# A change to a kernel

A Trainium2 kernel in Tile. Each change is traced through the code before it is run; then its result is given, and at the end why.

## The inputs

From the reference program:

~~~python
kernel_name = 'mk_adaln_ffn_d1_seqx_r4_7b7b92'
~~~

The reference program's inputs, by name, type and shape:

~~~text
x: float32 [8, 256, 1024]
itok_B_3_7: int32 [8]
L0_cond_weight: float32 [8, 1024, 1024]
L0_ffn_base_W: float32 [1024, 1024]
L0_ffn_base_b: float32 [1024]
L0_ffn_router_W: float32 [15, 1024]
L0_ffn_router_b: float32 [15]
L0_ffn_A: float32 [8, 16, 1024]
L0_ffn_B: float32 [8, 1024, 16]
L0_ffn_expert_map: int32 [15]
~~~

## The kernel

This version passes the check below.

~~~python
from contextlib import ExitStack
import concourse.bass as bass
import concourse.tile as tile
from concourse import mybir
from concourse._compat import with_exitstack
from concourse.bass import ds, ts
from concourse.masks import make_identity
F32 = mybir.dt.float32
I32 = mybir.dt.int32
AF = mybir.ActivationFunctionType
ALU = mybir.AluOpType
AX = mybir.AxisListType
SCALING = 32.0 / 16.0
@with_exitstack
def kernel_body(
    ctx: ExitStack,
    tc: tile.TileContext,
    xq: bass.AP,
    xr: bass.AP,
    ids: bass.AP,
    wq: bass.AP,
    bq: bass.AP,
    base_b: bass.AP,
    ar: bass.AP,
    router_b: bass.AP,
    bT: bass.AP,
    emap: bass.AP,
    outq: bass.AP,
):
    nc = tc.nc
    P = 128
    B = ids.shape[1]
    S = 256
    KC = 8
    KH = 4
    OH = 512
    NA = wq.shape[0]
    N = emap.shape[1]
    ER = bT.shape[0]
    E = (N + 1) // 2
    R = ER // E
    GB = 4
    NTT = S // P
    assert ER == P and E == 8 and B % GB == 0
    const = ctx.enter_context(tc.tile_pool(name="const", bufs=1))
    ypool = ctx.enter_context(tc.tile_pool(name="y", bufs=1))
    wpool = ctx.enter_context(tc.tile_pool(name="w", bufs=8))
    dram = ctx.enter_context(
        tc.tile_pool(name="scratch", bufs=1, space=bass.MemoryType.DRAM)
    )
    NS = 4
    left_raw = dram.tile([7, P, NS, 4 * P], F32, name="left_raw")
    left_sum = dram.tile([7, P, NS, 3 * P], F32, name="left_sum")
    ids_sb = const.tile([1, B], I32, name="ids_sb")
    nc.sync.dma_start(ids_sb, ids)
    rb = const.tile([P, N], F32, name="rb")
    nc.scalar.dma_start(rb, router_b.to_broadcast([P, N]))
    em_i = const.tile([P, N], I32, name="em_i")
    nc.scalar.dma_start(em_i, emap.to_broadcast([P, N]))
    bb = const.tile([P, KC], F32, name="bb")
    nc.scalar.dma_start(bb, base_b)
    ys = [
        ypool.tile([P, 2, 2, 2, 2, 2, S], F32, name=f"y{g}") for g in range(B // GB)
    ]
    hwTs = [const.tile([P, 2, 2, S], F32, name=f"hwT{g}") for g in range(B // GB)]
    up = const.tile([P, 3, 2, S], F32, name="up")
    upd = const.tile([P, 3, S], F32, name="upd")
    def weigh(b, route, ident, ar_sb, rpool, ps_h, ps_t):
        y = ys[b // GB]
        th, bi = b % GB // 2, b % 2
        h = rpool.tile([P, NTT, ER], F32, name="h")
        lg = rpool.tile([P, NTT, N], F32, name="lg")
        for j in range(NTT):
            ph = ps_h.tile([P, ER + N], F32, name="ph")
            for k in range(KC):
                nc.tensor.matmul(
                    ph,
                    lhsT=y[:, k // KH, th, k % KH // 2, bi, k % 2, ts(j, P)],
                    rhs=ar_sb[:, k, :],
                    start=(k == 0),
                    stop=(k == KC - 1),
                )
            nc.scalar.copy(h[:, j, :], ph[:, :ER])
            nc.vector.tensor_add(lg[:, j, :], ph[:, ER:], rb)
        mx = rpool.tile([P, NTT], F32, name="mx")
        nc.vector.tensor_reduce(mx, lg, AX.X, ALU.max)
        nc.vector.tensor_sub(lg, lg, mx.unsqueeze(2).to_broadcast([P, NTT, N]))
        ex = rpool.tile([P, NTT, N], F32, name="ex")
        nc.scalar.activation(ex, lg, AF.Exp)
        den = rpool.tile([P, NTT], F32, name="den")
        nc.vector.tensor_reduce(den, ex, AX.X, ALU.add)
        rden = rpool.tile([P, NTT], F32, name="rden")
        nc.vector.reciprocal(rden, den)
        pr = rpool.tile([P, NTT, N], F32, name="pr")
        nc.vector.tensor_mul(pr, ex, rden.unsqueeze(2).to_broadcast([P, NTT, N]))
        top = rpool.tile([P, NTT, 8], F32, name="top")
        rest = rpool.tile([P, NTT, N], F32, name="rest")
        for j in range(NTT):
            nc.vector.max(out=top[:, j, :], in_=pr[:, j, :])
            nc.vector.match_replace(
                out=rest[:, j, :],
                in_to_replace=top[:, j, :],
                in_values=pr[:, j, :],
                imm_value=0.0,
            )
        kept = rpool.tile([P, NTT, N], F32, name="kept")
        nc.vector.tensor_sub(kept, pr, rest)
        w = rpool.tile([P, NTT, E], F32, name="w")
        for j in range(NTT):
            kr = rpool.tile([P, E, N], F32, name="kr")
            nc.vector.tensor_mul(
                kr, route, kept[:, j, :].unsqueeze(1).to_broadcast([P, E, N])
            )
            nc.vector.tensor_reduce(w[:, j, :], kr, AX.X, ALU.add)
        hw = rpool.tile([P, NTT, ER], F32, name="hw")
        nc.vector.tensor_mul(
            hw.rearrange("p j (e r) -> p (j e) r", r=R),
            h.rearrange("p j (e r) -> p (j e) r", r=R),
            w.rearrange("p j e -> p (j e)").unsqueeze(2).to_broadcast([P, NTT * E, R]),
        )
        pt = ps_t.tile([P, S], F32, name="pt")
        for j in range(NTT):
            nc.tensor.transpose(pt[:, ts(j, P)], hw[:, j, :], ident)
        nc.vector.tensor_copy(hwTs[b // GB][:, th, bi, :], pt)
    with ExitStack() as phase:
        cpool = phase.enter_context(tc.tile_pool(name="c1", bufs=1))
        xpool = phase.enter_context(tc.tile_pool(name="x", bufs=2))
        tpool = phase.enter_context(tc.tile_pool(name="t", bufs=2))
        rpool = phase.enter_context(tc.tile_pool(name="route", bufs=2))
        mpool = phase.enter_context(tc.tile_pool(name="m", bufs=1))
        ps = phase.enter_context(
            tc.tile_pool(name="ps", bufs=2, space=bass.MemoryType.PSUM)
        )
        ps_h = phase.enter_context(
            tc.tile_pool(name="ps_h", bufs=1, space=bass.MemoryType.PSUM)
        )
        ps_t = phase.enter_context(
            tc.tile_pool(name="ps_t", bufs=1, space=bass.MemoryType.PSUM)
        )
        ident = cpool.tile([P, P], F32, name="ident")
        make_identity(nc, ident)
        em_f = cpool.tile([P, N], F32, name="em_f")
        nc.vector.tensor_copy(em_f, em_i)
        route = cpool.tile([P, E, N], F32, name="route")
        for e in range(E):
            nc.vector.tensor_scalar(
                route[:, e, :], em_f, float(e), SCALING, ALU.is_equal, ALU.mult
            )
        ar_sb = cpool.tile([P, KC, ER + N], F32, name="ar_sb")
        def block(acc, left, right, first, k_outer=False):
            order = [(m, k) for m in range(KH) for k in range(KH)]
            if k_outer:
                order.sort(key=lambda mk: mk[1])
            for n, (m, k) in enumerate(order):
                nc.tensor.matmul(
                    acc[:, m // 2, m % 2, :],
                    lhsT=left[:, k, ts(m, P)],
                    rhs=right[:, k, :],
                    start=(first and n == 0),
                    stop=(k == KH - 1),
                    skip_group_check=True,
                )
        spare = ys[-1].rearrange("p a b c d e t -> p (a b c d e t)")
        raw = spare[:, : 28 * P].rearrange("p (l q o) -> p l q o", l=7, q=4)
        summed = spare[:, 28 * P : 49 * P].rearrange("p (l q o) -> p l q o", l=7, q=3)
        def prepare(n):
            nc.sync.dma_start(spare[:, : 16 * P], bq[n])
            add, sub = nc.vector.tensor_add, nc.vector.tensor_sub
            add(raw[:, 4], raw[:, 3], raw[:, 2])
            sub(raw[:, 5], raw[:, 4], raw[:, 0])
            sub(raw[:, 3], raw[:, 0], raw[:, 3])
            sub(raw[:, 6], raw[:, 1], raw[:, 5])
            add(summed[:, :, 0], raw[:, :, 2], raw[:, :, 3])
            sub(summed[:, :, 1], summed[:, :, 0], raw[:, :, 0])
            sub(raw[:, :, 2], raw[:, :, 0], raw[:, :, 2])
            sub(summed[:, :, 2], raw[:, :, 1], summed[:, :, 1])
            for t, u in ((left_raw, raw), (left_sum, summed)):
                nc.sync.dma_start(
                    t[:, :, n].rearrange("l p f -> p l f"),
                    u.rearrange("p l q o -> p l (q o)"),
                )
        for b in range(B):
            x = xpool.tile([P, 2, 2, KH, P], F32, name="x")
            q = {n: wpool.tile([P, KH, OH], F32, name="wt") for n in ("a11", "a12", "a22", "a21")}
            def load_x(i, j):
                nc.sync.dma_start(
                    x[:, i, j].rearrange("p k t -> p (k t)"),
                    xq[b, :, ts(2 * i + j, KH * P)],
                )
            def load_w(name, i, parts=1):
                t, w = q[name].rearrange("p k o -> p (k o)"), KH * OH // parts
                for n in range(parts):
                    nc.sync.dma_start(
                        t[:, ts(n, w)],
                        wq[ds(adapter, 1), i, :, ts(n, w)].rearrange("e p f -> p (e f)"),
                    )
            if b == 0:
                load_x(0, 0)
            else:
                nc.sync.dma_start(x.rearrange("p i j k t -> p (i j k t)"), xq[b])
            adapter = nc.sync.value_load(ids_sb[0:1, b : b + 1], min_val=0, max_val=NA - 1)
            if b == 0:
                load_w("a11", 0, 4)
                load_x(1, 0)
                load_w("a12", 1, 4)
                load_x(0, 1)
                load_x(1, 1)
                load_w("a22", 3)
                load_w("a21", 2)
            else:
                load_w("a11", 0)
                load_w("a12", 1)
                load_w("a22", 3)
                load_w("a21", 2)
            if b == 0:
                nc.sync.dma_start(ar_sb.rearrange("p k n -> p (k n)"), ar)
                nc.sync.dma_start(up[:, :2].rearrange("p h q o -> p (h q o)"), bT)
                nc.vector.tensor_sub(up[:, 2], up[:, 0], up[:, 1])
                nc.vector.tensor_sub(upd, up[:, :, 0], up[:, :, 1])
            b11, b12, b21, b22 = x[:, 0, 0], x[:, 0, 1], x[:, 1, 0], x[:, 1, 1]
            t1 = tpool.tile([P, KH, P], F32, name="t1")
            nc.vector.tensor_sub(t1, b12, b11)
            t2 = tpool.tile([P, KH, P], F32, name="t2")
            nc.vector.tensor_sub(t2, b22, t1)
            t4 = tpool.tile([P, KH, P], F32, name="t4")
            nc.vector.tensor_sub(t4, b21, t2)
            nc.vector.tensor_sub(b12, b22, b12)
            a11, a12, a21, a22 = q["a11"], q["a12"], q["a21"], q["a22"]
            s1 = wpool.tile([P, KH, OH], F32, name="wt")
            nc.vector.tensor_add(s1, a21, a22)
            s2 = wpool.tile([P, KH, OH], F32, name="wt")
            nc.vector.tensor_sub(s2, s1, a11)
            nc.vector.tensor_sub(a21, a11, a21)
            s4 = wpool.tile([P, KH, OH], F32, name="wt")
            nc.vector.tensor_sub(s4, a12, s2)
            def out(oh, th):
                return ys[b // GB][:, oh, b % GB // 2, :, b % 2, :, ts(th, P)]
            pa = ps.tile([P, 2, 2, P], F32, name="pa")
            pb = ps.tile([P, 2, 2, P], F32, name="pb")
            pc = ps.tile([P, 2, 2, P], F32, name="pc")
            m1 = mpool.tile([P, 2, 2, P], F32, name="m1")
            u2 = mpool.tile([P, 2, 2, P], F32, name="u2")
            m5 = mpool.tile([P, 2, 2, P], F32, name="m5")
            block(pa, a11, b11, True, b == 0)
            nc.scalar.copy(m1, pa)
            block(pb, a12, b21, True, b == 0)
            nc.vector.tensor_add(out(0, 0), pb, m1)
            if b == 0:
                pd = ps.tile([P, 2, 2, P], F32, name="pb")
                block(pd, a22, t4, True)
                nc.scalar.copy(out(1, 0), pd)
            block(pc, s1, t1, True)
            nc.scalar.copy(m5, pc)
            block(pa, s2, t2, False)
            nc.scalar.copy(u2, pa)
            block(pc, s4, b22, False)
            nc.vector.tensor_add(out(0, 1), pc, u2)
            block(pa, a21, b12, False)
            nc.vector.tensor_add(out(1, 1), pa, m5)
            if b > 0:
                weigh(b - 1, route, ident, ar_sb, rpool, ps_h, ps_t)
            if b == 0:
                nc.vector.tensor_add(out(1, 0), pa, out(1, 0))
            else:
                block(pa, a22, t4, False)
                nc.scalar.copy(out(1, 0), pa)
            if b < NS:
                prepare(b)
        weigh(B - 1, route, ident, ar_sb, rpool, ps_h, ps_t)
    with ExitStack() as phase:
        tpool = phase.enter_context(tc.tile_pool(name="t2", bufs=1))
        lpool = phase.enter_context(tc.tile_pool(name="l2", bufs=8))
        mpool = phase.enter_context(tc.tile_pool(name="m2", bufs=1))
        qpool = phase.enter_context(tc.tile_pool(name="q2", bufs=6))
        xpool = phase.enter_context(tc.tile_pool(name="x2", bufs=3))
        ps = phase.enter_context(
            tc.tile_pool(name="ps", bufs=2, space=bass.MemoryType.PSUM)
        )
        def block(acc, left, right, first, up=None, hw=None):
            for mi in range(2):
                for k in range(2):
                    nc.tensor.matmul(
                        acc[:, mi, :],
                        lhsT=left[:, 2 * k + mi, :],
                        rhs=right[:, k, :],
                        start=(first and mi == 0 and k == 0),
                        stop=(up is None and k == 1),
                        skip_group_check=True,
                    )
                if up is not None:
                    nc.tensor.matmul(
                        acc[:, mi, :],
                        lhsT=up[:, ts(mi, P)],
                        rhs=hw,
                        start=False,
                        stop=True,
                        skip_group_check=True,
                    )
        def product(left, right, base, into, u=None, hw=None):
            ra = wpool.tile([P, NS, 4 * P], F32, name="wt")
            nc.sync.dma_start(
                ra.rearrange("p s f -> p (s f)"), left_raw[left].rearrange("p s f -> p (s f)")
            )
            su = wpool.tile([P, NS, 3 * P], F32, name="wt")
            nc.sync.dma_start(
                su.rearrange("p s f -> p (s f)"), left_sum[left].rearrange("p s f -> p (s f)")
            )
            a11, a12, s3, a22 = (ra[:, :, ts(n, P)] for n in range(4))
            s1, s2, s4 = (su[:, :, ts(n, P)] for n in range(3))
            b11, b12, b21, b22 = right[:, 0, 0], right[:, 0, 1], right[:, 1, 0], right[:, 1, 1]
            def minus(x, y):
                t = lpool.tile([P, 2, S], F32, name="lt")
                nc.vector.tensor_sub(t, x, y)
                return t
            t1 = minus(b12, b11)
            t2 = minus(b22, t1)
            t3 = minus(b22, b12)
            t4 = minus(b21, t2)
            def take(dst, acc, i, j):
                if base is None:
                    nc.scalar.copy(dst, acc)
                else:
                    nc.vector.tensor_add(dst, acc, base(i, j))
            def term(i, j):
                if u is None:
                    return ()
                if (i, j) == (0, 1):
                    return upd[:, u, :], hw[:, 1, :]
                return up[:, u, i, :], hw[:, j, :]
            pa = ps.tile([P, 2, S], F32, name="pa")
            pb = ps.tile([P, 2, S], F32, name="pb")
            pc = ps.tile([P, 2, S], F32, name="pc")
            c11, c12, c21, c22 = into(0, 0), into(0, 1), into(1, 0), into(1, 1)
            block(pa, a11, b11, True)
            take(c11, pa, 0, 0)
            block(pc, s1, t1, True, *term(1, 1))
            take(c22, pc, 1, 1)
            block(pa, s2, t2, False)
            take(c12, pa, 0, 1)
            block(pb, a12, b21, True, *term(0, 0))
            nc.vector.tensor_add(c11, pb, c11)
            yield 0, 0, c11
            block(pa, s3, t3, False)
            nc.vector.tensor_add(c22, pa, c22)
            yield 1, 1, c22
            block(pc, s4, b22, False, *term(0, 1))
            nc.vector.tensor_add(c12, pc, c12)
            yield 0, 1, c12
            block(pa, a22, t4, False, *term(1, 0))
            take(c21, pa, 1, 0)
            yield 1, 0, c21
        def fresh(i, j):
            return qpool.tile([P, 2, S], F32, name="q")
        for g in range(B // GB):
            y, hw = ys[g], hwTs[g]
            def finish(oh, th, i, j, q):
                n = ((g * 2 + oh) * 2 + th) * 4 + 2 * i + j
                xt = xpool.tile([P, 2, S], F32, name="xt")
                nc.sync.dma_start(xt.rearrange("p m t -> p (m t)"), xr[n])
                for mi in range(2):
                    c = oh * KH + 2 * i + mi
                    nc.vector.scalar_tensor_tensor(
                        q[:, mi], xt[:, mi], bb[:, c : c + 1], q[:, mi], ALU.add, ALU.add
                    )
                nc.sync.dma_start(outq[n], q.rearrange("p m t -> p (m t)"))
            def flat(t):
                return t.rearrange("p i j k o -> p (i j k o)")
            b11, b12, b21, b22 = y[:, 0, 0], y[:, 0, 1], y[:, 1, 0], y[:, 1, 1]
            u = mpool.tile([P, 2, 2, 2, S], F32, name="u")
            v = mpool.tile([P, 2, 2, 2, S], F32, name="v")
            def at(t):
                return lambda i, j: t[:, i, j]
            for _ in product(0, b11, None, at(u)):
                pass
            for r in product(1, b21, at(u), fresh, 0, hw[:, 0]):
                finish(0, 0, *r)
            nc.vector.tensor_sub(flat(b11), flat(b12), flat(b11))
            t2 = tpool.tile([P, 2, 2, 2, S], F32, name="t2")
            nc.vector.tensor_sub(flat(t2), flat(b22), flat(b11))
            for _ in product(5, t2, at(u), at(u)):
                pass
            for _ in product(4, b11, at(u), at(v), 1, hw[:, 1]):
                pass
            for r in product(6, b22, at(v), fresh, 2, hw[:, 1]):
                finish(0, 1, *r)
            nc.vector.tensor_sub(flat(b12), flat(b22), flat(b12))
            for i, j, q in product(3, b12, None, fresh):
                nc.vector.tensor_add(u[:, i, j], u[:, i, j], q)
                nc.vector.tensor_add(q, v[:, i, j], q)
                finish(1, 1, i, j, q)
            nc.vector.tensor_sub(flat(b21), flat(b21), flat(t2))
            for r in product(2, b21, at(u), fresh, 1, hw[:, 0]):
                finish(1, 0, *r)
def kernel(**inputs):
    import numpy as _np
    import concourse.bacc as _bacc
    import concourse.tile as _tile
    from concourse import mybir as _mybir
    from concourse.bass_utils import run_bass_kernel_spmd as _run
    a = {name: _np.asarray(v) for name, v in inputs.items()}
    x = a["x"]
    nb, ns, d = x.shape
    down = a["L0_ffn_A"].reshape(-1, d)
    up = a["L0_ffn_B"].transpose(0, 2, 1).reshape(-1, d)
    both = _np.concatenate([down, a["L0_ffn_router_W"]], axis=0).T
    def quarters(w):
        w = w.reshape(-1, 2, d // 2, 2, d // 256, 128).transpose(0, 1, 3, 5, 4, 2)
        return w.reshape(-1, 4, 128, d // 256 * (d // 2))
    base = a["L0_ffn_base_W"].reshape(2, 2, 2, 128, 2, 2, 2, 128)
    base = base.transpose(6, 2, 7, 0, 4, 1, 5, 3).reshape(4, 128, 4, -1)
    base = base[:, :, [0, 1, 3, 2]]
    laid = {
        "xq": x.reshape(nb, 2, 128, 2, d // 256, 128)
        .transpose(0, 5, 3, 1, 4, 2)
        .reshape(nb, 128, -1),
        "xr": x.reshape(nb // 4, 2, 2, ns, 2, 2, 2, 128)
        .transpose(0, 4, 1, 5, 2, 7, 6, 3)
        .reshape(nb // 4 * 16, 128, -1),
        "ids": a["itok_B_3_7"].reshape(1, nb),
        "wq": quarters(a["L0_cond_weight"]),
        "bq": base.reshape(4, 128, -1),
        "base_b": a["L0_ffn_base_b"].reshape(d // 128, 128).T,
        "ar": both.reshape(d // 128, 128, -1).transpose(1, 0, 2).reshape(128, -1),
        "router_b": a["L0_ffn_router_b"].reshape(1, -1),
        "bT": up,
        "emap": a["L0_ffn_expert_map"].reshape(1, -1),
    }
    nc = _bacc.Bacc("TRN2", target_bir_lowering=False, num_devices=1)
    arrays, args = {}, []
    for name, v in laid.items():
        v = _np.ascontiguousarray(v)
        arrays[f"in_{name}_dram"] = v
        args.append(
            nc.dram_tensor(
                f"in_{name}_dram", v.shape, _mybir.dt.from_np(v.dtype), kind="ExternalInput"
            ).ap()
        )
    shape = laid["xr"].shape
    args.append(nc.dram_tensor("out_0_dram", shape, F32, kind="ExternalOutput").ap())
    with _tile.TileContext(nc) as tc:
        kernel_body(tc, *args)
    r = _run(nc, [arrays], core_ids=[0])
    got = r.results[0]["out_0_dram"]
    got = got.reshape(nb // 4, 2, 2, 2, 2, 128, 2, ns).transpose(0, 2, 4, 7, 1, 3, 6, 5)
    return _np.ascontiguousarray(got).reshape(nb, ns, d)
~~~

## The check

Each version is built for the chip and then run in the instruction-level simulator with its race detector on. The run must end, and the outputs must be finite and agree with the reference within bounds. A version can fail by a data race, a semaphore race, a deadlock, NaN or inf, wrong values, a read of memory that it has not written, or a refusal by the build. The simulator fills memory that was never written with NaN and refuses most reads of bytes that still belong to an earlier tile. Tile gives a tile its slot at its first write; tiles of one tag take their slots in the order in which the code first writes them, while other ready work may be reordered; a deadlock over slots is found when the kernel is built. The race detector takes semaphore waits and drains, with what follows from them, as order. Queue order serves between TensorE's matmuls and transposes, except in the row-tile case below; on another engine it does not order a compute instruction's write after an earlier compute instruction's read, whatever the distance. It also counts as data races, when nothing orders them, two engines on one PSUM bank and 32-partition quadrant, reads included; two matmuls from different row tiles of one tiling mode into one bank and quadrant; and two Pool instructions in which different Q7 cores both read or both write the same 16 partitions, the cores being counted from each operand's start partition. A wait on an engine's compute instruction covers its earlier compute instructions. Most reads of SBUF or PSUM bytes last written under another tensor's name are refused, padding included.

## Change 1, to the kernel above

~~~diff
--- before.py
+++ after.py
@@ -65,7 +65,7 @@
     hwTs = [const.tile([P, 2, 2, S], F32, name=f"hwT{g}") for g in range(B // GB)]
     up = const.tile([P, 3, 2, S], F32, name="up")
     upd = const.tile([P, 3, S], F32, name="upd")
-    def weigh(b, route, ident, ar_sb, rpool, ps_h, ps_t):
+    def project(b, ar_sb, rpool, ps_h):
         y = ys[b // GB]
         th, bi = b % GB // 2, b % 2
         h = rpool.tile([P, NTT, ER], F32, name="h")
@@ -87,6 +87,8 @@
         nc.vector.tensor_sub(lg, lg, mx.unsqueeze(2).to_broadcast([P, NTT, N]))
         ex = rpool.tile([P, NTT, N], F32, name="ex")
         nc.scalar.activation(ex, lg, AF.Exp)
+        return h, ex
+    def weigh(h, ex, route, rpool):
         den = rpool.tile([P, NTT], F32, name="den")
         nc.vector.tensor_reduce(den, ex, AX.X, ALU.add)
         rden = rpool.tile([P, NTT], F32, name="rden")
@@ -97,6 +99,7 @@
         rest = rpool.tile([P, NTT, N], F32, name="rest")
         for j in range(NTT):
             nc.vector.max(out=top[:, j, :], in_=pr[:, j, :])
+        for j in range(NTT):
             nc.vector.match_replace(
                 out=rest[:, j, :],
                 in_to_replace=top[:, j, :],
@@ -118,16 +121,19 @@
             h.rearrange("p j (e r) -> p (j e) r", r=R),
             w.rearrange("p j e -> p (j e)").unsqueeze(2).to_broadcast([P, NTT * E, R]),
         )
+        return hw
+    def turn(b, hw, ident, ps_t):
         pt = ps_t.tile([P, S], F32, name="pt")
         for j in range(NTT):
             nc.tensor.transpose(pt[:, ts(j, P)], hw[:, j, :], ident)
-        nc.vector.tensor_copy(hwTs[b // GB][:, th, bi, :], pt)
+        nc.scalar.copy(hwTs[b // GB][:, b % GB // 2, b % 2, :], pt)
     with ExitStack() as phase:
         cpool = phase.enter_context(tc.tile_pool(name="c1", bufs=1))
         xpool = phase.enter_context(tc.tile_pool(name="x", bufs=2))
         tpool = phase.enter_context(tc.tile_pool(name="t", bufs=2))
         rpool = phase.enter_context(tc.tile_pool(name="route", bufs=2))
         mpool = phase.enter_context(tc.tile_pool(name="m", bufs=1))
+        prep = phase.enter_context(tc.tile_pool(name="prep", bufs=1))
         ps = phase.enter_context(
             tc.tile_pool(name="ps", bufs=2, space=bass.MemoryType.PSUM)
         )
@@ -160,34 +166,43 @@
                     stop=(k == KH - 1),
                     skip_group_check=True,
                 )
-        spare = ys[-1].rearrange("p a b c d e t -> p (a b c d e t)")
-        raw = spare[:, : 28 * P].rearrange("p (l q o) -> p l q o", l=7, q=4)
-        summed = spare[:, 28 * P : 49 * P].rearrange("p (l q o) -> p l q o", l=7, q=3)
+        spare = prep.tile([P, 28, P], F32, name="spare")
+        def prepare_load(n):
+            blocks = 12 if n < NS else 16
+            nc.sync.dma_start(
+                spare[:, :blocks].rearrange("p q o -> p (q o)"),
+                bq[n % NS, :, : blocks * P],
+            )
         def prepare(n):
-            nc.sync.dma_start(spare[:, : 16 * P], bq[n])
             add, sub = nc.vector.tensor_add, nc.vector.tensor_sub
-            add(raw[:, 4], raw[:, 3], raw[:, 2])
-            sub(raw[:, 5], raw[:, 4], raw[:, 0])
-            sub(raw[:, 3], raw[:, 0], raw[:, 3])
-            sub(raw[:, 6], raw[:, 1], raw[:, 5])
+            ls = 3 if n < NS else 4
+            raw = spare[:, : 4 * ls].rearrange("p (l q) o -> p l q o", l=ls)
+            summed = spare[:, 4 * ls : 7 * ls].rearrange("p (l q) o -> p l q o", l=ls)
+            if ls == 4:
+                add(raw[:, 2], raw[:, 3], raw[:, 2])
+                sub(raw[:, 3], raw[:, 0], raw[:, 3])
+                sub(raw[:, 0], raw[:, 2], raw[:, 0])
+                sub(raw[:, 1], raw[:, 1], raw[:, 0])
             add(summed[:, :, 0], raw[:, :, 2], raw[:, :, 3])
             sub(summed[:, :, 1], summed[:, :, 0], raw[:, :, 0])
             sub(raw[:, :, 2], raw[:, :, 0], raw[:, :, 2])
             sub(summed[:, :, 2], raw[:, :, 1], summed[:, :, 1])
+            lo = 3 if ls == 4 else 0
             for t, u in ((left_raw, raw), (left_sum, summed)):
                 nc.sync.dma_start(
-                    t[:, :, n].rearrange("l p f -> p l f"),
+                    t[lo : lo + ls, :, n % NS].rearrange("l p f -> p l f"),
                     u.rearrange("p l q o -> p l (q o)"),
                 )
-        for b in range(B):
+        def load(b):
             x = xpool.tile([P, 2, 2, KH, P], F32, name="x")
-            q = {n: wpool.tile([P, KH, OH], F32, name="wt") for n in ("a11", "a12", "a22", "a21")}
+            q = {}
             def load_x(i, j):
                 nc.sync.dma_start(
                     x[:, i, j].rearrange("p k t -> p (k t)"),
                     xq[b, :, ts(2 * i + j, KH * P)],
                 )
             def load_w(name, i, parts=1):
+                q[name] = wpool.tile([P, KH, OH], F32, name="wt")
                 t, w = q[name].rearrange("p k o -> p (k o)"), KH * OH // parts
                 for n in range(parts):
                     nc.sync.dma_start(
@@ -205,18 +220,13 @@
                 load_w("a12", 1, 4)
                 load_x(0, 1)
                 load_x(1, 1)
-                load_w("a22", 3)
-                load_w("a21", 2)
             else:
                 load_w("a11", 0)
                 load_w("a12", 1)
-                load_w("a22", 3)
-                load_w("a21", 2)
-            if b == 0:
-                nc.sync.dma_start(ar_sb.rearrange("p k n -> p (k n)"), ar)
-                nc.sync.dma_start(up[:, :2].rearrange("p h q o -> p (h q o)"), bT)
-                nc.vector.tensor_sub(up[:, 2], up[:, 0], up[:, 1])
-                nc.vector.tensor_sub(upd, up[:, :, 0], up[:, :, 1])
+            load_w("a22", 3)
+            load_w("a21", 2)
+            return x, q
+        def turns(x):
             b11, b12, b21, b22 = x[:, 0, 0], x[:, 0, 1], x[:, 1, 0], x[:, 1, 1]
             t1 = tpool.tile([P, KH, P], F32, name="t1")
             nc.vector.tensor_sub(t1, b12, b11)
@@ -225,48 +235,94 @@
             t4 = tpool.tile([P, KH, P], F32, name="t4")
             nc.vector.tensor_sub(t4, b21, t2)
             nc.vector.tensor_sub(b12, b22, b12)
-            a11, a12, a21, a22 = q["a11"], q["a12"], q["a21"], q["a22"]
-            s1 = wpool.tile([P, KH, OH], F32, name="wt")
-            nc.vector.tensor_add(s1, a21, a22)
-            s2 = wpool.tile([P, KH, OH], F32, name="wt")
-            nc.vector.tensor_sub(s2, s1, a11)
-            nc.vector.tensor_sub(a21, a11, a21)
-            s4 = wpool.tile([P, KH, OH], F32, name="wt")
-            nc.vector.tensor_sub(s4, a12, s2)
+            return t1, t2, t4
+        def first_sum(q):
+            q["s1"] = wpool.tile([P, KH, OH], F32, name="wt")
+            nc.vector.tensor_add(q["s1"], q["a21"], q["a22"])
+        def other_sums(q):
+            q["s2"] = wpool.tile([P, KH, OH], F32, name="wt")
+            nc.vector.tensor_sub(q["s2"], q["s1"], q["a11"])
+            if q is first:
+                q["s4"] = wpool.tile([P, KH, OH], F32, name="wt")
+                nc.vector.tensor_sub(q["s4"], q["a12"], q["s2"])
+                nc.vector.tensor_sub(q["a21"], q["a11"], q["a21"])
+            else:
+                nc.vector.tensor_sub(q["a21"], q["a11"], q["a21"])
+                q["s4"] = wpool.tile([P, KH, OH], F32, name="wt")
+                nc.vector.tensor_sub(q["s4"], q["a12"], q["s2"])
+        EN = mybir.EngineType
+        phase.enter_context(
+            tc.manual_schedule(engines={EN.PE, EN.DVE, EN.Activation, EN.SP})
+        )
+        x, q = load(0)
+        first = q
+        nc.sync.dma_start(ar_sb.rearrange("p k n -> p (k n)"), ar)
+        t1, t2, t4 = turns(x)
+        waiting = None
+        for b in range(B):
+            last = b == B - 1
             def out(oh, th):
                 return ys[b // GB][:, oh, b % GB // 2, :, b % 2, :, ts(th, P)]
+            b11, b12, b21, b22 = x[:, 0, 0], x[:, 0, 1], x[:, 1, 0], x[:, 1, 1]
+            if not last:
+                x, nq = load(b + 1)
+            if b > 0:
+                prepare(b - 1)
+            prepare_load(b)
+            if b == 1:
+                nc.sync.dma_start(up[:, :2].rearrange("p h q o -> p (h q o)"), bT)
             pa = ps.tile([P, 2, 2, P], F32, name="pa")
             pb = ps.tile([P, 2, 2, P], F32, name="pb")
             pc = ps.tile([P, 2, 2, P], F32, name="pc")
             m1 = mpool.tile([P, 2, 2, P], F32, name="m1")
             u2 = mpool.tile([P, 2, 2, P], F32, name="u2")
             m5 = mpool.tile([P, 2, 2, P], F32, name="m5")
-            block(pa, a11, b11, True, b == 0)
+            block(pa, q["a11"], b11, True, b == 0)
             nc.scalar.copy(m1, pa)
-            block(pb, a12, b21, True, b == 0)
+            if waiting:
+                turn(*waiting, ident, ps_t)
+            block(pb, q["a12"], b21, True, b == 0)
             nc.vector.tensor_add(out(0, 0), pb, m1)
             if b == 0:
+                first_sum(q)
+                other_sums(q)
                 pd = ps.tile([P, 2, 2, P], F32, name="pb")
-                block(pd, a22, t4, True)
+                block(pd, q["a22"], t4, True)
                 nc.scalar.copy(out(1, 0), pd)
-            block(pc, s1, t1, True)
+            if not last:
+                nt1, nt2, nt4 = turns(x)
+            block(pc, q["s1"], t1, True)
             nc.scalar.copy(m5, pc)
-            block(pa, s2, t2, False)
+            block(pa, q["s2"], t2, False)
             nc.scalar.copy(u2, pa)
-            block(pc, s4, b22, False)
-            nc.vector.tensor_add(out(0, 1), pc, u2)
-            block(pa, a21, b12, False)
-            nc.vector.tensor_add(out(1, 1), pa, m5)
             if b > 0:
-                weigh(b - 1, route, ident, ar_sb, rpool, ps_h, ps_t)
+                h, ex = project(b - 1, ar_sb, rpool, ps_h)
+            if last:
+                prepare(b)
+            else:
+                first_sum(nq)
             if b == 0:
+                block(pc, q["s4"], b22, False)
+                block(pa, q["a21"], b12, False)
+                nc.vector.tensor_add(out(1, 1), pa, m5)
                 nc.vector.tensor_add(out(1, 0), pa, out(1, 0))
             else:
-                block(pa, a22, t4, False)
+                block(pa, q["a21"], b12, False)
+                nc.vector.tensor_add(out(1, 1), pa, m5)
+                waiting = b - 1, weigh(h, ex, route, rpool)
+                block(pc, q["s4"], b22, False)
+                block(pa, q["a22"], t4, False)
                 nc.scalar.copy(out(1, 0), pa)
-            if b < NS:
-                prepare(b)
-        weigh(B - 1, route, ident, ar_sb, rpool, ps_h, ps_t)
+            if not last:
+                other_sums(nq)
+                q, t1, t2, t4 = nq, nt1, nt2, nt4
+            nc.vector.tensor_add(out(0, 1), pc, u2)
+            if b == 1:
+                nc.vector.tensor_sub(up[:, 2], up[:, 0], up[:, 1])
+                nc.vector.tensor_sub(upd, up[:, :, 0], up[:, :, 1])
+        turn(*waiting, ident, ps_t)
+        h, ex = project(B - 1, ar_sb, rpool, ps_h)
+        turn(B - 1, weigh(h, ex, route, rpool), ident, ps_t)
     with ExitStack() as phase:
         tpool = phase.enter_context(tc.tile_pool(name="t2", bufs=1))
         lpool = phase.enter_context(tc.tile_pool(name="l2", bufs=8))
@@ -377,14 +433,14 @@
             nc.vector.tensor_sub(flat(b11), flat(b12), flat(b11))
             t2 = tpool.tile([P, 2, 2, 2, S], F32, name="t2")
             nc.vector.tensor_sub(flat(t2), flat(b22), flat(b11))
-            for _ in product(5, t2, at(u), at(u)):
+            for _ in product(3, t2, at(u), at(u)):
                 pass
-            for _ in product(4, b11, at(u), at(v), 1, hw[:, 1]):
+            for _ in product(5, b11, at(u), at(v), 1, hw[:, 1]):
                 pass
-            for r in product(6, b22, at(v), fresh, 2, hw[:, 1]):
+            for r in product(4, b22, at(v), fresh, 2, hw[:, 1]):
                 finish(0, 1, *r)
             nc.vector.tensor_sub(flat(b12), flat(b22), flat(b12))
-            for i, j, q in product(3, b12, None, fresh):
+            for i, j, q in product(6, b12, None, fresh):
                 nc.vector.tensor_add(u[:, i, j], u[:, i, j], q)
                 nc.vector.tensor_add(q, v[:, i, j], q)
                 finish(1, 1, i, j, q)
~~~

### Trace

1. Diff, hunk by hunk.
   - `weigh` is split into `project` (ps_h "ph", h, lg, mx, ex), `weigh` (den to hw) and `turn` (ps_t "pt", hwTs, now copied out by ScalarE).
   - The max and match_replace loops are separated.
   - A pool `prep` is added, bufs=1, with `spare` [P, 28, P] replacing the alias on `ys[-1]`.
   - `prepare_load` and `prepare` now run for every b, with 3 levels for n < 4 and 4 levels for n >= 4.
   - `load(b)` creates its "wt" tiles inside `load_w`; `turns`, `first_sum` and `other_sums` hold the differences.
   - `manual_schedule` is entered over PE, DVE, Activation and SP.
   - The main loop calls `load(b + 1)` at the top of trip b. The up/upd work moves to b == 1.
   - Phase 2 renumbers its products: 5→3, 4→5, 6→4, 3→6.

2. What is B? The earlier kernel used `ys[-1]` as scratch while b < 4, and `B % GB == 0`. B=4 would overwrite outputs and B=12 would add 36 KiB to an already large total, so B=8. Then n=0..3 writes levels 0..2 and n=4..7 writes levels 3..6 at `n % NS` = 0..3. Every byte of left_raw and left_sum is written.

3. Is the level algebra the same? Before: raw4=r3+r2, raw5=raw4-r0, raw3=r0-r3, raw6=r1-raw5. Now slot 2=r3+r2, slot 3=r0-r3, slot 0=slot 2-r0, slot 1=r1-slot 0. With lo=3, DRAM level 3 holds old 5, level 4 old 6, level 5 old 4 and level 6 old 3. The calls `product(3, t2`, `product(5, b11`, `product(4, b22` and `product(6, b12` match this. With 3 levels, blocks 0..11 are loaded and 12..20 hold summed; with 4, 0..15 and 16..27. All fit in 28.

4. SBUF in bytes per partition, N padded to 16.
   - const: 32+64+64+32+8192+6144+3072 = 17600. y: 65536. w: 8×8192 = 65536.
   - c1: 512+64+512+4608 = 5696. x: 16384. t: 12288. m: 6144. prep: 14336.
   - route: 2×(1024+128+32+128+32+32+128+64+128+128+64+512+1024) = 6848.
   - Sum: 210368. The Trainium skill's SBUF page gives 224 KiB less 16 KiB, about 208 KiB. It fits with about 2,500 left.

5. PSUM: pa, pb and pc take two banks each, ph one, pt one; that makes 8. At b=0, pb and pd use both "pb" slots. Trip 1's pb waits for the first pb's reader, `tensor_add(out(0, 0), pb, m1)`, which comes earlier in DVE order. No cycle there.

6. New operands: `nc.scalar.copy` of pt reads fp32 PSUM and writes SBUF, which ScalarE may do. In `turn`, hw comes from the previous `weigh`, written before. The matmuls read `up` only in phase 2, after the b == 1 load and subtractions. These close.

7. Tag "wt" has 8 slots: `tc.tile_pool(name="w", bufs=8)` is untouched by the diff. First writes in code order:
   - `x, q = load(0)`: a11, a12, a22, a21 of trip 0, tiles 1 to 4.
   - Trip 0 top, `x, nq = load(b + 1)`: a11, a12, a22, a21 of trip 1, tiles 5 to 8.
   - Trip 0, `if b == 0: first_sum(q)`: s1 of trip 0, tile 9. Then s2 and s4, tiles 10 and 11.

8. Can any of tiles 1 to 8 be released before tile 9 is first written?
   - a11(0): `block(pa, q["a11"], ...)` is before, but `tensor_sub(q["s2"], q["s1"], q["a11"])` reads it and needs s1.
   - a12(0): `tensor_sub(q["s4"], q["a12"], q["s2"])` reads it and needs s2, hence s1.
   - a22(0) and a21(0): both are inputs of the very instruction `tensor_add(q["s1"], q["a21"], q["a22"])` that wants the slot.
   - a11(1), a12(1), a22(1), a21(1): read by `first_sum(nq)`, `other_sums(nq)` and trip 1's blocks, all later, and `manual_schedule` lists DVE and PE.
   None is free. s1(0) waits for a slot whose release waits for s1(0).

9. Could s1(0) take its slot before the trip 1 DMAs? Tiles of one tag get first writes in code order, and all four loads of trip 1 stand before `first_sum(q)`. They depend on nothing but ids and free slots, so they take slots 5 to 8. The old code wrote s1, s2 and s4 (tiles 5 to 7) ahead of the next trip's loads, so it needed 7 slots at once.

10. Is this a miscount of the pattern in general? Trip 1: on entry a11, a12, a22, a21, s1, s2, s4 hold 7 slots. a11(2) takes the eighth. a12(2), a22(2), a21(2) and s1(2) take the slots that the blocks on a11, a12, s1 and s2 free, all of them before `first_sum(nq)`. s2(2) and s4(2) follow the blocks on a21, s4 and a22. The steady trips fit in exactly 8, and the last trip loads nothing. Only trip 0, where its own sums come after the next load, needs a ninth.

11. Remaining places: `prepare(b - 1)` is followed by `prepare_load(b)` on the same `spare`. The store reads before the new load writes, and these are tracked accesses of one tile. `prepare(b)` in the last trip follows its own load. The internals of `manual_schedule` are not printed; nothing printed gives the pool another slot or moves the DVE write ahead.

12. Weighing: space, algebra and coverage hold. The slot cycle in trip 0 is certain on every schedule that keeps the tag order, and it is met while the kernel is built, before values or races can be judged. The forecast is a deadlock over the "wt" slots at s1 of trip 0.

Verdict before the run: it deadlocks (chance of passing: 6 in 100).

### Result

The version deadlocked.

~~~text
DeadlockException: Deadlock detected!
Tile wt_225 (needed by I-226, InstTensorTensor from kernel.py::241) is waiting for a slot of tag 'wt' (without tag= or offset=, a tile's tag is its name) of pool 'w' (bufs=8); all of that tag's slots are held by wt_140, wt_146, wt_153, wt_155, wt_176, wt_178, wt_180, wt_182.
Tile x_333 (needed by I-334, InstDMACopy from kernel.py::215) is waiting for a slot of tag 'x' (without tag= or offset=, a tile's tag is its name) of pool 'x' (bufs=2); all of that tag's slots are held by x_129, x_165.
If the tiles on a line above must be live at the same time, raise bufs= for their tag or give some of them another tag.
  line 496, in kernel: with _tile.TileContext(nc) as tc:
~~~

## Trying a fix

Steps 7 to 9 found it: wt_225, wanted by I-226 at line 241, is s1 of trip 0, and the eight listed holders are both trips' loads. x_333 is blocked behind that stall. Trip 0's three sums must precede the second load in "wt" order.

~~~diff
--- before.py
+++ after.py
@@ -265,5 +265,5 @@
                 return ys[b // GB][:, oh, b % GB // 2, :, b % 2, :, ts(th, P)]
             b11, b12, b21, b22 = x[:, 0, 0], x[:, 0, 1], x[:, 1, 0], x[:, 1, 1]
-            if not last:
+            if b > 0 and not last:
                 x, nq = load(b + 1)
             if b > 0:
@@ -287,4 +287,5 @@
                 first_sum(q)
                 other_sums(q)
+                x, nq = load(b + 1)
                 pd = ps.tile([P, 2, 2, P], F32, name="pb")
                 block(pd, q["a22"], t4, True)
~~~

Trip 0 now writes four weights and three sums first, seven slots. Then a11 of trip 1 takes the eighth, and the next four tiles follow the releases of a11, a12, a22 and s1. prepare_load(0) now precedes load(1) on SP, harmlessly. Space is unchanged and later trips keep their order. What remains is a race, a value fault or an ordering limit of manual_schedule that the deadlock hid; the DVE, PE and SP orders recounted show no further cycle. Chance of passing: 83 in 100.

The patched version passed the check.

The run confirms that both hunks together remove the slot cycle and that no hidden second fault shows; neither hunk was tested alone, and nothing was run on a chip. The patch cures the fault. It gives up part of the early load: in trip 0, `load(b + 1)` now stands behind `prepare_load(b)` on the SP queue and behind the sums in tag order.

## Why change 1 failed

Within a tag, slots go out at first write in code order, as the check states, and a slot returns only after its tile's last access, read or write. In the kernel before the change, `s1`, `s2` and `s4` were written in the same trip as their inputs, ahead of the next trip's loads. That order kept seven tiles live and left one slot over.

On a chip. The build stops while the instructions are being ordered, so no program exists and nothing reaches a chip.

The trace in hindsight. The forecast was right, and steps 7 to 9 decided it. The space sum in step 4 recounts to 210368, leaving about 2,500, so a ninth slot of 8192 bytes would not have fitted. Step 11 rested on the unprinted inside of `manual_schedule`; the result shows that it neither added a slot nor moved the write ahead. The patched version keeps the level renumbering, the space total, the `spare` reuse and the steady trips of step 10, so those doubts close for the simulator. The trace did not foresee the `x` line, a consequence of the same cycle.

To carry over. When loads for the next trip are hoisted above work that still allocates from the same tag, count that tag's first writes in code order, trip 0 separately from the steady trips, and check that for each tile beyond `bufs` some holder can be released without waiting for that tile's own first write.
